# A change to a kernel

A Trainium2 kernel in raw Bass. Each change is traced through the code before it is run; then its result is given, and at the end why.

## The inputs

From the reference program:

~~~python
kernel_name = 'mk_seq_postln_d1_jaxref_r8_3568e0'
~~~

The reference program's inputs, by name, type and shape:

~~~text
L0_attn_x: float32 [2, 1024, 128]
L0_attn_Wq: float32 [128, 128]
L0_attn_bq: float32 [128]
L0_attn_Wk: float32 [128, 128]
L0_attn_bk: float32 [128]
L0_attn_Wv: float32 [128, 128]
L0_attn_bv: float32 [128]
L0_attn_Wo: float32 [128, 128]
L0_attn_bo: float32 [128]
L0_attn_Wpk: float32 [128, 128]
L0_attn_bpk: float32 [128]
L0_attn_Wpq: float32 [128, 128]
L0_attn_bpq: float32 [128]
L0_attn_rel_emb: float32 [128, 128]
L0_ffn_W1: float32 [8, 128, 256]
L0_ffn_b1: float32 [8, 256]
L0_ffn_W3: float32 [8, 128, 256]
L0_ffn_b3: float32 [8, 256]
L0_ffn_W2: float32 [8, 256, 128]
L0_ffn_b2: float32 [8, 128]
L0_ffn_Wg: float32 [128, 8]
L0_ffn_bg: float32 [8]
L0_ffn_Wf: float32 [128, 128]
L0_ffn_bf: float32 [128]
~~~

## The kernel

This version passes the check below. Parts that the changes do not touch are left out, as marked.

~~~python
import concourse.bass as bass
from concourse import mybir
from contextlib import ExitStack
F32 = mybir.dt.float32
BF16 = mybir.dt.bfloat16
F32R = mybir.dt.float32r
ALU = mybir.AluOpType
ACT = mybir.ActivationFunctionType
AX_X = mybir.AxisListType.X
B, T, D = 2, 1024, 128
H, DK = 16, 8
P = 128
NT = T // P
UNITS = B * H
# ... lines 15 to 18 left out
QH = 512
SCALE = 1.0 / 24.0 ** 0.5
LOW = -3.0e38
NE, HID = 8, 256
EPS = 1e-5
B_L, A_L, B_R, A_R, BASE_ROWS, M_ROW, T_ROWS = 48, 51, 54, 57, 60, 126, 128
# ... lines 25 to 28 left out
def head_mask(nc, pool, mask, sem, done):
    nc.gpsimd.memset(mask[:], 1.0).then_inc(sem, 1)
    pool.wait_ge(sem, done + 1)
    nc.gpsimd.affine_select(out=mask[:], in_=mask[:], compare_op=ALU.is_ge, fill=0.0, base=0,
                            pattern=[[-DK, H]], channel_multiplier=1).then_inc(sem, 1)
    pool.wait_ge(sem, done + 2)
    nc.gpsimd.affine_select(out=mask[:], in_=mask[:], compare_op=ALU.is_ge, fill=0.0, base=DK - 1,
                            pattern=[[DK, H]], channel_multiplier=-1).then_inc(sem, 1)
    pool.wait_ge(sem, done + 3)
def load_parts(sp, scratch, u, order, dst, done):
    if order is Q_ORDER:
        for r0, reps, part in ((0, 3, 0), (24, 2, 1), (40, 1, 2)):
            sp.dma_start(dst[r0:r0 + 8 * reps], bass.AP(scratch, (u * 3 + part) * DK * T,
                                                        [[0, reps], [T, DK], [1, T]])).then_inc(done, 16)
    else:
        for r0, parts in ((0, 3), (24, 2), (40, 1)):
            sides = [[0, 2]] if len(dst.shape) == 3 else []
            sp.dma_start(dst[r0:r0 + 8 * parts], bass.AP(scratch, u * 3 * DK * T,
                                                         [[T, parts * DK]] + sides + [[1, T]])).then_inc(done, 16)
def split_parts(keep):
    room = keep["probs"][:].rearrange("p n q -> p (n q)").bitcast(BF16)
    return room, [room[:, w * 3 * B * T:(w + 1) * 3 * B * T].rearrange("p (k t) -> p k t", k=3) for w in range(2)]
def store_parts(queue, scr, keep, which, b):
    parts = split_parts(keep)[1]
    for part in range(3):
# ... lines 54 to 59 stand in the diff
        def sb(name, shape, dt=F32):
            return ctx.enter_context(nc.sbuf_tensor(name, shape, dt))
        def sem(name):
            return ctx.enter_context(nc.semaphore(name))
# ... lines 64 to 68 left out
        xT = sb("xT", [P, B * T])
# ... lines 70 to 72 left out
        qk = sb("qk", [P, 2, B * T])
        rest = sb("rest", [P, 3, T])
# ... lines 75 to 79 left out
        ends = sb("ends", [P, 2, 2 * H])
        far = sb("far", [P, T])
        farparts = room[:, 6 * B * T:6 * B * T + 3 * T].rearrange("p (k t) -> p k t", k=3)
# ... lines 83 to 89 stand in the diff
        pe_bank, copied = sem("pe_bank"), sem("copied")
        first_part, rest_done, second_part = sem("first_part"), sem("rest_done"), sem("second_part")
# ... lines 92 to 98 left out
        block = ctx.enter_context(nc.Block())
# ... lines 100 to 102 left out
        def table_rows(queue, which, order, done):
            for r, part in enumerate(order):
# ... lines 105 to 134 left out
        def _(pool):
# ... lines 136 to 163 left out
            for half, bound in ((0, HALF), (1, HALF + S)):
# ... lines 165 to 168 left out
                pool.wait_ge(masks, 10 + half)
# ... lines 170 to 177 left out
            nc.gpsimd.memset(keep["kst"][:], 1.0).then_inc(rows_set, 1)
            pool.wait_ge(rows_set, 2)
            nc.gpsimd.memset(keep["qst"][0:ONES_ROWS], 1.0).then_inc(rows_set, 1)
            pool.wait_ge(rows_set, 3)
            nc.gpsimd.memset(keep["qst"][ONES_ROWS:T_ROWS], 0.0).then_inc(rows_set, 1)
# ... lines 183 to 186 left out
            for dst in (keep["kst"][B_R:B_R + 6, :, 0, :], keep["kst"][B_L:B_L + 6, :, 1, :],
                        keep["qst"][BASE_ROWS:ONES_ROWS, :, :]):
                rows = dst.shape[0]
                pool.dma_start(dst, zrow[0:rows, :].unsqueeze(1).to_broadcast([rows, 4, T])).then_inc(keep["rows_in"], 16)
# ... lines 191 to 315 left out
        def _(v):
# ... lines 317 to 321 left out
            def rest_parts(src, rem, out, done):
                step(nc.vector.tensor_tensor(rem, src, out[0], ALU.subtract))
                step(nc.vector.tensor_copy(out[1], rem))
                nc.vector.tensor_tensor(out[2], rem, out[1], ALU.subtract).then_inc(done, 1)
            def rest_of(c):
# ... lines 327 to 329 left out
                nc.vector.tensor_tensor(rest[:, c % 3, :], chunk_src(*CHUNKS[c]), chunk_part(*CHUNKS[c], 0),
                                        ALU.subtract).then_inc(rest_done, 1)
            def third(c):
                v.wait_ge(rest_done, c + 1)
                v.wait_ge(second_part, c + 1)
                nc.vector.tensor_tensor(chunk_part(*CHUNKS[c], 2), rest[:, c % 3, :], chunk_part(*CHUNKS[c], 1),
                                        ALU.subtract).then_inc(split, 1)
# ... lines 337 to 383 left out
def gate_part(nc, step, t, b, part, done):
# ... lines 385 to 389 left out
    if part == 0:
        step(nc.vector.tensor_reduce(gmax, logit, AX_X, ALU.max))
        nc.vector.tensor_tensor(logit, logit, gmax.unsqueeze(2).to_broadcast([P, NT, NE]), ALU.subtract).then_inc(done, 1)
# ... lines 393 to 411 left out
def up_weights(keep):
    w3, w1 = (keep["raw"][i][:].rearrange("p a t s -> p (a t s)").rearrange("p (e h) -> p e h", e=NE) for i in range(2))
    flat = lambda x, r: x.rearrange(r)[:, 0:NE * HID].rearrange("p (e h) -> p e h", e=NE)
    w3_hi = flat(keep["tab"][:].rearrange("p a h s -> p (a h s)").bitcast(F32R), "p f -> p f")
    w1_hi = flat(keep["rawqk"][:].rearrange("p a t -> p (a t)").bitcast(F32R), "p f -> p f")
    w3_lo = flat(keep["skew0"][:].bitcast(F32R), "p t c -> p (t c)")
    w1_lo = flat(keep["pskew0"][:].bitcast(F32R), "p a c -> p (a c)")
    return w3, w1, w3_hi, w1_hi, w3_lo, w1_lo
def attention(nc, a, scr, keep):
    ctx = ExitStack()
    with ctx:
        def sb(name, shape, dt=F32):
            return ctx.enter_context(nc.sbuf_tensor(name, shape, dt))
        def sem(name):
            return ctx.enter_context(nc.semaphore(name))
        ident, identb, swap = keep["ident"], keep["identb"], keep["swap"]
        tab = keep["tab"]
        qst, kst = ([keep[n][:, i] for i in range(4)] for n in ("qst", "kst"))
# ... lines 430 to 440 left out
        probs = keep["probs"]
# ... lines 442 to 444 left out
        mrow = sb("mrow", [2 * NT, P], BF16)
        pvs = [sb(f"pvs{i}", [P, QH]) for i in range(2)]
# ... lines 447 to 453 stand in the diff
        misc_b = misc[:].bitcast(BF16)
        zeroed = sem("zeroed")
# ... lines 456 to 462 left out
        nat_done, near_done, far_done = sem("nat_done"), sem("near_done"), sem("far_done")
# ... lines 464 to 466 left out
        t_done, exp_done = sem("t_done"), sem("exp_done")
# ... lines 468 to 473 left out
        def natural_pieces(t):
            lo, hi = near_cols(t)
            edge = t * P + HALF
            pieces = []
            for at, c0, c1, side in ((0, lo, edge, 0), (edge - lo, edge, hi, 1), (hi - lo, 0, lo, 0), (hi, hi, T, 1)):
                while c1 > c0:
                    n = min(c1 - c0, QH - at % QH)
                    if pieces and at % QH and pieces[-1][2:] == (c0, side):
# ... lines 482 to 486 left out
        def slots():
            return range(-SLOTS_BEFORE, UNITS + SLOTS_AFTER)
        def unit(u):
            return 0 <= u < UNITS
        def rel_count(u, kind):
            return 2 * (u - 1) + kind + 1
        LAG = 5
# ... lines 494 to 499 stand in the diff
        RAW_AT = {1: 0, 2: 1, 3: 2, 4: 3}
        EARLY = SLOTS_BEFORE
        PROJ_AT = {H + 2: ("context", 0), H + 3: ("project", 0), H + 4: ("context", 1), H + 5: ("project", 1),
                   H + 9: ("tokens", 0), H + 10: ("tokens", 1), H + 11: ("gates", 0)}
        ROOT_AT, NORM_AT, LOW_AT = H + 7, H + 8, H + 12
        mv, stats, rstd = keep["mv"], keep["stats"], keep["rstd"]
        x_hi, x_lo = keep["x_hi0"], keep["x_lo0"]
        p_done, p_copied, p_read = sem("p_done"), sem("p_copied"), sem("p_read")
# ... lines 508 to 514 stand in the diff
        def wait_projected(eng, s):
            if s - 1 in PROJ_AT:
# ... lines 517 to 523 left out
        block = ctx.enter_context(nc.Block())
        @block.sync
        def _(sp):
            sp.wait_ge(keep["parts_stored"][0], 16 * 6)
            for s in slots():
# ... lines 529 to 540 left out
                if unit(u):
# ... lines 542 to 547 left out
                    for kind, dst in enumerate((qst[i][A_L:A_L + 3], qst[i][A_R:A_R + 3], kst[i][B_L:B_L + 3, 0],
                                                kst[i][B_R:B_R + 3, 1])):
                        row = ((u // H) * 4 + kind) * H + u % H
                        sp.dma_start(dst, bass.AP(scr["far"], row * 3 * T, [[T, 3], [1, T]])).then_inc(done, 16)
                u = s + 1
                if unit(u):
# ... lines 554 to 564 left out
                    if u >= 2:
                        sp.wait_ge(near_done, NT * (u - 1))
                        sp.wait_ge(nat_done, NT * (u - 1))
# ... lines 568 to 577 left out
            w3, w1 = up_weights(keep)[0:2]
            for kind in range(2):
                sp.wait_ge(skew_out[kind], 16 * UNITS)
# ... lines 581 to 590 left out
        def _(pool):
# ... lines 592 to 620 left out
            for s in slots():
# ... lines 622 to 624 left out
                if NORM_AT <= s < NORM_AT + 2:
                    g = s - NORM_AT
                    pool.wait_ge(b0_inv, 1)
                    for i in range(4 * g, 4 * g + 4):
                        nc.gpsimd.tensor_scalar(keep["xb"][:, i, :], keep["xb"][:, i, :], mv[:, i, 0:1], rstd[:, i:i + 1],
                                                ALU.subtract, ALU.mult).then_inc(b0_norm, 1)
                if LOW_AT <= s < LOW_AT + 2:
                    g = s - LOW_AT
                    tiles = slice(4 * g, 4 * g + 4)
                    pool.wait_ge(p_done, len(PROJ_AT))
                    pool.wait_ge(p_copied, 4)
                    nc.gpsimd.tensor_tensor(x_lo[:, tiles, :], keep["ctx"][:, tiles, :], x_hi[:, tiles, :], ALU.subtract)\
                        .then_inc(keep["lo0_done"], 1)
                if s == BIAS_AT:
# ... lines 639 to 641 left out
                    nc.gpsimd.tensor_tensor(x, x, keep["bf"][:].unsqueeze(1).to_broadcast([P, NT, D]), ALU.add)\
                        .then_inc(keep["x1_bf0"], 1)
                if not unit(u):
                    if unit(s):
# ... lines 646 to 657 stand in the diff
                    if kind == 1 and unit(s):
                        set_v(s)
                    if u == 0:
                        continue
# ... lines 662 to 670 left out
                    nc.gpsimd.tensor_tensor(r[:, kind], r[:, kind], fix[:], ALU.subtract).then_inc(rel_done, 1)
        @block.tensor
        def _(pe):
            def natural(u, t):
# ... lines 675 to 685 left out
                if n >= 2:
                    pe.wait_ge(near_done, n - 1)
                    pe.wait_ge(far_done, n - 1)
                o, q, k = nat[t % 2], qst[u % 4], kst[u % 4]
                pk = pskew[u % 2]
                lo, hi = near_cols(t)
# ... lines 692 to 696 left out
                c, x = t * P - lo, HALF + t // 2 * 2 * S + HALF
# ... lines 698 to 708 left out
                                            start=False, stop=True, is_transpose=True, skip_group_check=True)
                last.then_inc(nat_done, 1)
# ... lines 711 to 724 stand in the diff
                n0, n1 = max(h0, (kt - 1) * P), min(h1, (kt + 2) * P)
                for side, c0, c1 in ((1, h0, min(h1, (kt - 1) * P)), (0, max(h0, (kt + 2) * P), h1)):
# ... lines 727 to 730 left out
                if n1 > n0:
                    for qt, x0 in ((kt - 1, 2 * P), (kt, P), (kt + 1, 0)):
                        c = qt * P
                        if h0 <= c < h1 and 0 <= qt < NT:
                            last = nc.tensor.matmul(o[:, c - h0:c - h0 + P], G[:, qt, x0:x0 + P],
                                                    ident[:], start=first, stop=True,
# ... lines 737 to 742 stand in the diff
                        natural(s, t)
                    if t == MT_AT and unit(s - 1):
# ... lines 745 to 749 left out
                        elif unit(s + 1):
# ... lines 751 to 758 left out
                    if t in PV_AT:
                        lag, g = PV_AT[t]
                        u = s - lag
                        if unit(u):
                            pe.wait_ge(exp_done, 16 * u + 4 * g + 4)
# ... lines 764 to 766 left out
                                pe.wait_ge(pv_copied, u)
                            for j in range(4):
# ... lines 769 to 774 stand in the diff
                        if unit(s + 2):
                            pe.wait_ge(raw_copied, 4 * (s + 2) + 4)
                        elif unit(s - 1):
# ... lines 778 to 783 left out
                    if t in RAW_AT and unit(s + 2):
                        u, r = s + 2, RAW_AT[t]
                        kind, half = r // 2, r % 2
# ... lines 787 to 802 left out
                if s in PROJ_AT:
                    kind, g = PROJ_AT[s]
                    pe.wait_ge(fin_step, 2 * (s - 2) + 1)
                    if kind == "context":
                        pe.wait_ge(fin_done, H)
                        for i in range(4):
                            last = nc.tensor.transpose(misc[:, i * P:(i + 1) * P], keep["ctx"][:, 4 * g + i, :], ident[:])
# ... lines 810 to 812 left out
                            last = nc.tensor.matmul(misc[:, i * P:(i + 1) * P], keep["ctx"][:, 4 * g + i, :],
                                                    keep["woT"][:], start=True, stop=True)
# ... lines 815 to 822 left out
                            last = nc.tensor.matmul(misc[:, i * NE:(i + 1) * NE], keep["ctx"][:, i, :], keep["wg"][:],
                                                    start=True, stop=True)
                    last.then_inc(p_done, 1)
        @block.scalar
        def _(act):
            for s in slots():
                for t in range(NT):
                    if t == MT_AT and unit(s - 1):
# ... lines 831 to 836 left out
                        act.dma_start(qst[u % 4][M_ROW:T_ROWS, :].rearrange("r (t c) -> r t c", c=P), mrow[:])\
                            .then_inc(m_rows, 16)
                    u, tiles = t_tiles(s, t)
                    for n in tiles:
                        g = 16 * u + n
                        act.wait_ge(t_done, g + 1)
                        if g == 0:
                            for b in range(B):
                                act.wait_ge(keep["parts_stored"][b], 16 * 6)
                            act.wait_ge(keep["far_stored"], 16)
# ... lines 847 to 853 stand in the diff
                        lo, hi = near_cols(i)
                        g = near[u % 2][:, i, lo - (i - 1) * P:hi - (i - 1) * P]
                        nc.scalar.activation(g, g, ACT.Identity, bias=m_hat[:, i:i + 1]).then_inc(sub_act, 1)
                    if t == PVS_AT and unit(s - 2):
# ... lines 858 to 862 left out
                    if t in RAW_AT and unit(s + 2):
                        u, r = s + 2, RAW_AT[t]
                        kind, half = r // 2, r % 2
# ... lines 866 to 868 left out
                        bank = (misc, tps[0], tps[1], pv)[r] if u < EARLY else misc
                        nc.scalar.activation(raw[u % 2][:, kind, 4 * half:4 * half + 4, :].rearrange("p t s -> p (t s)"),
                                             bank[:], ACT.Copy).then_inc(raw_copied, 1)
# ... lines 872 to 877 stand in the diff
                    if kind == "tokens":
                        nc.scalar.activation(x_hi[:, 4 * g:4 * g + 4, :].rearrange("p t d -> p (t d)"), misc[:], ACT.Copy)
# ... lines 880 to 882 left out
        def _(v):
# ... lines 884 to 886 left out
            for kind, (mask, col) in enumerate(((keep["cmask"], S - 1), (keep["pmask"], 0))):
# ... lines 888 to 895 left out
                nc.vector.tensor_tensor(r[:, kind], r[:, kind], tmp, ALU.subtract).then_inc(rel_early, 1)
# ... lines 897 to 915 left out
                nc.vector.tensor_tensor(keep["ctx"][:, b * NT:(b + 1) * NT, h * DK:(h + 1) * DK],
                                        csum[:, :, 0:DK], crec[:].unsqueeze(2).to_broadcast([P, NT, DK]),
                                        ALU.mult).then_inc(fin_done, 1)
            for s in slots():
                for t in range(NT):
                    if unit(s):
                        u = s
                        v.wait_ge(nat_done, NT * u + t + 1)
# ... lines 924 to 929 left out
                        lo, hi = near_cols(t)
                        x0 = lo - (t - 1) * P
                        x1 = x0 + hi - lo
                        nc.vector.tensor_tensor_reduce(out=near[u % 2][:, t, x0:x1], in0=nat[t % 2][:, 0:hi - lo],
                                                       in1=skew[u % 2][:, t, x0:x1], scale=1.0, scalar=LOW,
                                                       op0=ALU.add, op1=ALU.max,
                                                       accum_out=st[:, t, 0:1]).then_inc(near_done, 1)
                        nc.vector.reduce_max(st[:, t, 1:2], nat[t % 2][:, hi - lo:T], AX_X).then_inc(far_done, 1)
# ... lines 938 to 952 left out
                    for part in GATE_AT.get((s, t), ()):
                        if part == 0:
                            v.wait_ge(p_read, p_before(UNITS, ("project", "gates")))
                        if part == 1:
                            v.wait_ge(g0_exp, 1)
                        if part == 2:
                            v.wait_ge(rel_done, rel_count(UNITS - 1, 1))
# ... lines 960 to 962 left out
                    if s == UNITS and t == 3:
                        w3, w1, w3_hi, w1_hi = up_weights(keep)[0:4]
                        v.wait_ge(keep["w_in2"], 32)
# ... lines 966 to 971 stand in the diff
                            v.wait_ge(m_hat_done, u + 1)
                        for i in SUB_AT[t]:
                            lo, hi = near_cols(i)
                            g = near[u % 2][:, i, lo - (i - 1) * P:hi - (i - 1) * P]
                            nc.vector.tensor_scalar(g, g, m_hat[:, i:i + 1], None, ALU.add).then_inc(sub_done, 1)
                if unit(s):
                    v.wait_ge(near_done, NT * (s + 1))
                    v.wait_ge(far_done, NT * (s + 1))
# ... lines 980 to 1002 left out
def ffn(nc, a, scr, keep, out):
    ctx = ExitStack()
    NTOK = B * NT
    GROUPS = NTOK // 4
    PAIRS = 3
    with ctx:
        def sb(name, shape, dt=F32):
            return ctx.enter_context(nc.sbuf_tensor(name, shape, dt))
        def sem(name):
            return ctx.enter_context(nc.semaphore(name))
        ident = keep["ident"]
        w3_hi, w1_hi, w3_lo, w1_lo = up_weights(keep)[2:6]
        x_hi, x_lo = ([keep[n + "0"], sb(n + "1", [P, NT, P], F32R)] for n in ("x_hi", "x_lo"))
# ... lines 1016 to 1026 left out
        stats, mv, rstd, logit, epsc = (keep[n] for n in ("stats", "mv", "rstd", "logit", "epsc"))
# ... lines 1028 to 1032 left out
        h3b = [sb(f"h3b{i}", [P, QH]) for i in range(2)]
        hg = [sb(f"hg{i}", [P, 2, QH]) for i in range(2)]
        hf = [sb(f"hf{i}", [P, 2, QH]) for i in range(2)]
        h_hi, h_lo = (sb(n, [P, PAIRS, 2, QH], F32R) for n in ("h_hi", "h_lo"))
# ... lines 1037 to 1043 stand in the diff
        w2_in = [sem(f"w2_in{i}") for i in range(2)]
        w2_hi_done, w2_lo_done = sem("w2_hi_done"), sem("w2_lo_done")
# ... lines 1046 to 1048 left out
        st_done, x_lo_rest = sem("st_done"), sem("x_lo_rest")
        x1T, x1T_c, lg, lgc = sem("x1T"), sem("x1T_c"), sem("lg"), sem("lgc")
# ... lines 1051 to 1057 stand in the diff
        od_act, od_pool, od_last, stored = (sem(n) for n in ("od_act", "od_pool", "od_last", "stored"))
        block = ctx.enter_context(nc.Block())
# ... lines 1060 to 1065 stand in the diff
            for e in (0, 1, 2, 3, 4, NE, 5, 6, 7):
                entries.append((g, e, PER_GROUP * g + (14 if e == NE else 2 * e + DOWN_LAG)))
        ENTRY = {(g, e): k for k, (g, e, _) in enumerate(entries)}
# ... lines 1069 to 1081 left out
        def reused(eng, pair):
            if pair >= PAIRS:
# ... lines 1084 to 1100 stand in the diff
            return halves[g // HALF_G][:, i:i + 4, :]
        def tile1(g, i):
            return 4 * (g - HALF_G) + i
        @block.sync
        def _(sp):
            w2v = a["L0_ffn_W2"].rearrange("e (c p) o -> p e c o", p=P)
            for i in range(2):
                part = slice(i * NE // 2, (i + 1) * NE // 2)
                sp.dma_start(w2[:, part], w2v[:, part]).then_inc(w2_in[i], 16)
            def weights(g):
                half = g % HALF_G
                if g >= HALF_G:
                    sp.wait_ge(mixed, NE * (g - HALF_G + 1))
                for e0, e1, done in ((0, 2, g_first[half]), (2, NE, g_rest[half])):
                    src = bass.AP(scr["gates"], ((g // HALF_G) * NE + e0) * NT * P + 4 * half * P,
                                  [[0, P], [NT * P, e1 - e0], [1, QH]])
                    sp.dma_start(weight[:, NE * half + e0:NE * half + e1, :], src).then_inc(done, 16)
# ... lines 1118 to 1138 left out
        def _(pool):
            def low(n):
                wait_high(pool, n)
                if n // 2 < LAST // 2:
                    pool.wait_ge(hfd, n // 2 + 1)
# ... lines 1144 to 1146 left out
                nc.gpsimd.tensor_tensor(h_lo[:, pair % PAIRS, c, :], hf[pair % 2][:, c, :], h_hi[:, pair % PAIRS, c, :],
                                        ALU.subtract).then_inc(lod, 1)
# ... lines 1149 to 1153 left out
            for m in range(LAST):
                low(m)
                if m in LOW_M:
# ... lines 1157 to 1159 left out
                    nc.gpsimd.tensor_tensor(group(x_lo, g), xT[:, i:i + 4, :], group(x_hi, g), ALU.subtract).then_inc(x_lo_rest, 1)
# ... lines 1161 to 1166 left out
            for i in range(NT, NT + 4):
                nc.gpsimd.tensor_scalar(y[:, i, :], y[:, i, :], mv[:, i, 0:1], rstd[:, i:i + 1],
                                        ALU.subtract, ALU.mult).then_inc(od_pool, 1)
        @block.tensor
        def _(pe):
# ... lines 1172 to 1181 left out
            def down_entry(k):
# ... lines 1183 to 1191 left out
                else:
# ... lines 1193 to 1195 left out
                    hi, lo = h_hi[:, pair % PAIRS], h_lo[:, pair % PAIRS]
# ... lines 1197 to 1215 left out
            pe.wait_ge(keep["w_hi_done"], 2)
            pe.wait_ge(keep["w_lo_done"], 2)
            pe.wait_ge(keep["lo0_done"], 2)
            for n, (g, e, c) in enumerate(units):
# ... lines 1220 to 1222 left out
                if n in GWT_AT:
                    b = GWT_AT[n]
# ... lines 1225 to 1228 left out
                        pe.wait_ge(lgc, 1)
                    nc.tensor.transpose(ps[SIDE][0:NT * NE, 0:P], gwx[:, b].rearrange("p e t -> p (e t)"), ident[:])\
# ... lines 1231 to 1236 stand in the diff
                        else:
                            pe.wait_ge(hgd, (j - UP) // 2 + 1)
                    o, cols = ps[j % UP], slice(c * P, (c + 1) * P)
                    nc.tensor.matmul(o[:], w_h[:, e, cols], x_h, start=True, stop=False)
                    nc.tensor.matmul(o[:], w_l[:, e, cols], x_h, start=False, stop=False)
                    nc.tensor.matmul(o[:], w_h[:, e, cols], x_l, start=False, stop=True).then_inc(up, 1)
# ... lines 1243 to 1286 left out
        def _(act):
            def flat(x):
                return x.rearrange("p t d -> p (t d)")
            def silu_high(pair):
                act.wait_ge(hgd, 2 * pair + 2)
                reused(act, pair)
                nc.scalar.activation(h_hi[:, pair % PAIRS], hg[pair % 2][:], ACT.Silu).then_inc(hid, 1)
            def silu_full(pair):
                if pair >= 2:
                    act.wait_ge(lod, 2 * (pair - 1))
                nc.scalar.activation(hf[pair % 2][:], hg[pair % 2][:], ACT.Silu).then_inc(hfd, 1)
            def silu_last(c):
                pair = LAST // 2
                act.wait_ge(hgd, 2 * pair + c + 1)
                if c == 0:
                    reused(act, pair)
                nc.scalar.activation(h_hi[:, pair % PAIRS, c, :], hg[pair % 2][:, c, :], ACT.Silu).then_inc(last_hi, 1)
# ... lines 1304 to 1310 stand in the diff
                    b = GWT_AT[n]
                    act.wait_ge(gwTd, b + 1)
                    nc.scalar.activation(gwT[b][:], ps[SIDE][0:NT * NE, 0:P], ACT.Copy).then_inc(gwTc, 1)
                act.wait_ge(up, 2 * n + 1)
                if n >= 2:
                    act.wait_ge(hgd, n - 1)
                nc.scalar.activation(h3b[n % 2][:], ps[2 * n % UP][:], ACT.Identity, bias=b3[:, e, c:c + 1])\
                    .then_inc(h3c, 1)
                if n in CONTEXT_AT:
# ... lines 1320 to 1322 left out
                    nc.scalar.activation(flat(xT[:, i:i + 4, :]), ps[SIDE][:], ACT.Copy).then_inc(ctxT_c, 1)
                if n in TOKENS_AT:
# ... lines 1325 to 1328 left out
                    nc.scalar.activation(flat(xT[:, i:i + 4, :]), ps[SIDE][:], ACT.Copy).then_inc(x1T_c, 1)
# ... lines 1330 to 1333 left out
                if n == ROOT_AT:
                    act.wait_ge(rs, 2)
                    nc.scalar.activation(rstd[:, NT:NTOK], mv[:, NT:NTOK, 1], ACT.Sqrt, bias=epsc[:]).then_inc(rt, 1)
                if n == NORM_AT:
                    act.wait_ge(rr, 1)
                if NORM_AT <= n < NORM_AT + 4:
                    for i in range(NT + 2 * (n - NORM_AT), NT + 2 * (n - NORM_AT) + 2):
                        nc.scalar.activation(x1[:, i, :], y[:, i, :], ACT.Identity, bias=nmr[:, i:i + 1],
                                             scale=rstd[:, i:i + 1]).then_inc(x1_done, 1)
                if n == GATES_AT + 2:
                    act.wait_ge(glog, 1)
                    nc.scalar.activation(gate[:, NT:NTOK, :], logit[:, NT:NTOK, :], ACT.Exp).then_inc(gexp, 1)
# ... lines 1346 to 1351 left out
            nc.scalar.activation(rstd[:, 0:i], mv[:, 0:i, 1], ACT.Sqrt, bias=epsc[:]).then_inc(rt2, 1)
            act.wait_ge(rr2, 1)
            for j in range(NT):
                nc.scalar.activation(y[:, j, :], y[:, j, :], ACT.Identity, bias=nmr[:, j:j + 1],
                                     scale=rstd[:, j:j + 1]).then_inc(od_act, 1)
            act.wait_ge(rs2, GROUPS)
            nc.scalar.activation(rstd[:, i:NTOK], mv[:, i:NTOK, 1], ACT.Sqrt, bias=epsc[:]).then_inc(rt2, 1)
        @block.vector
        def _(v):
# ... lines 1361 to 1378 left out
            def output(g, bank):
                v.wait_ge(fin, g + 1)
                if g == 0:
                    v.wait_ge(keep["x1_bf0"], 1)
# ... lines 1383 to 1386 left out
            def weigh(k):
# ... lines 1388 to 1391 left out
                half, use = g % HALF_G, g // HALF_G + 1
                v.wait_ge(g_first[half] if e < 2 else g_rest[half], 16 * use)
# ... lines 1394 to 1396 left out
                nc.vector.tensor_tensor(dst, ps[DOWN[k % 2]][:], weight[:, NE * half + e, :], ALU.mult).then_inc(mixed, 1)
# ... lines 1398 to 1414 left out
            for n, (g, e, c) in enumerate(units):
                v.wait_ge(h3c, n + 1)
                v.wait_ge(up, 2 * n + 2)
                if n >= 4:
                    v.wait_ge(hid, n // 2 - 1)
                    v.wait_ge(hfd, n // 2 - 1)
                nc.vector.scalar_tensor_tensor(out=hg[n // 2 % 2][:, c, :], in0=ps[(2 * n + 1) % UP][:], scalar=b1[:, e, c:c + 1],
                                               in1=h3b[n % 2][:], op0=ALU.add, op1=ALU.mult).then_inc(hgd, 1)
                if n < 4:
                    half = slice((n % 2) * NE // 2, (n % 2 + 1) * NE // 2)
                    if n < 2:
                        v.wait_ge(w2_in[n], 16)
                        nc.vector.tensor_copy(w2_hi[:, half], w2[:, half]).then_inc(w2_hi_done, 1)
                    else:
                        v.wait_ge(w2_hi_done, n - 1)
                        nc.vector.tensor_tensor(w2_lo[:, half], w2[:, half], w2_hi[:, half], ALU.subtract).then_inc(w2_lo_done, 1)
# ... lines 1431 to 1482 left out
            for i in range(NTOK - 4, NTOK):
                nc.vector.tensor_scalar(y[:, i, :], y[:, i, :], mv[:, i, 0:1], rstd[:, i:i + 1],
                                        ALU.subtract, ALU.mult).then_inc(od_last, 1)
# ... lines 1486 to 1489 left out
def build(nc, a, out):
    scr = {
        "qparts": nc.dram_tensor("qparts", [UNITS, 3, DK, T], BF16, kind="Internal"),
        "kparts": nc.dram_tensor("kparts", [UNITS, 3, DK, T], BF16, kind="Internal"),
        "far": nc.dram_tensor("far_rows", [P, 3, T], BF16, kind="Internal"),
        "tab": nc.dram_tensor("pos_parts", [3, P, 2 * S], BF16, kind="Internal"),
        "gates": nc.dram_tensor("gates_by_expert", [B, NT * NE, P], F32, kind="Internal"),
        "ring": nc.dram_tensor("skew_ring", [2, 2, NT * P, 2 * S], F32, kind="Internal"),
# ... lines 1498 to 1504 stand in the diff
                                ("v", [P, B * NT, D], F32),
                                ("ctx", [P, B * NT, D], F32)):
            keep[name] = ctx.enter_context(nc.sbuf_tensor(name, shape, dt))
        keep["probs"] = ctx.enter_context(nc.sbuf_tensor("probs", [P, 16, QH], F32))
        keep["tab"] = ctx.enter_context(nc.sbuf_tensor("tab", [P, 2, H, S], BF16))
        keep["rawqk"] = ctx.enter_context(nc.sbuf_tensor("rawqk", [P, 4, T], BF16))
        keep["raw"] = [ctx.enter_context(nc.sbuf_tensor(f"raw{i}", [P, 2, NT, S], F32)) for i in range(2)]
        keep["skew0"] = ctx.enter_context(nc.sbuf_tensor("skew0", [P, NT, NEAR], F32))
        keep["pskew0"] = ctx.enter_context(nc.sbuf_tensor("pskew0", [P, 2, 2 * (HALF + NT // 2 * S)], F32))
        for name, shape in (("b1", [P, NE, 2]), ("b3", [P, NE, 2]), ("wg", [P, NE]), ("bg", [P, NE])):
            keep[name] = ctx.enter_context(nc.sbuf_tensor(name, shape, F32))
        NTOK = B * NT
        for name, shape in (("stats", [P, NTOK, 6]), ("mv", [P, NTOK, 2]), ("rstd", [P, NTOK]), ("epsc", [P, 1]),
# ... lines 1518 to 1520 left out
            keep[name] = ctx.enter_context(nc.sbuf_tensor(name, shape, F32))
# ... lines 1522 to 1528 stand in the diff
            keep["qst"] = stacks.enter_context(nc.sbuf_tensor("qst", [T_ROWS, 4, T], BF16))
            keep["kst"] = stacks.enter_context(nc.sbuf_tensor("kst", [T_ROWS, 4, 2, T], BF16))
            for n, name in enumerate(("rawq", "rawk")):
                keep[name] = [keep["rawqk"][:, 2 * n + i, :] for i in range(2)]
            keep["parts_stored"] = [stacks.enter_context(nc.semaphore(f"parts_stored{b}")) for b in range(B)]
            keep["far_stored"] = stacks.enter_context(nc.semaphore("far_stored"))
            keep["rows_in"] = stacks.enter_context(nc.semaphore("rows_in"))
            keep["raw_in"] = [stacks.enter_context(nc.semaphore(f"raw_in{i}")) for i in range(2)]
# ... lines 1537 to 1552 left out
~~~

## The check

Each version is built for the chip and then run in the instruction-level simulator with its race detector on. The run must end, and the outputs must be finite and agree with the reference within bounds. A version can fail by a data race, a semaphore race, a deadlock, NaN or inf, wrong values, a read of memory that it has not written, or a refusal by the build. The simulator fills memory that was never written with NaN and refuses most reads of bytes that still belong to an earlier tile.

## Change 1, to the kernel above

~~~diff
--- before.py
+++ after.py
@@ -54,6 +54,8 @@
         dst = bass.AP(scr[("qparts", "kparts")[which]], (b * H * 3 + part) * DK * T,
                       [[3 * DK * T, H], [T, DK], [1, T]])
         queue.dma_start(dst, parts[which][:, part, b * T:(b + 1) * T]).then_inc(keep["parts_stored"][b], 16)
+def score_halves(keep):
+    return [n[:, c * QH:(c + 1) * QH] for n in keep["nat"] for c in range(2)]
 def prologue(nc, a, scr, keep):
     ctx = ExitStack()
     with ctx:
@@ -83,7 +85,7 @@
         zrow = room[0:6, 6 * B * T + 3 * T:6 * B * T + 4 * T]
         zeros = sb("zeros", [P, S])
         hmask = sb("hmask", [P, H])
-        ps = [ctx.enter_context(nc.psum_tensor(f"pp{i}", [P, QH], F32)) for i in range(8)]
+        ps = score_halves(keep) + [ctx.enter_context(nc.psum_tensor(f"pp{i}", [P, QH], F32)) for i in range(4)]
         x_in, w_in, b_in, brow_in = sem("x_in"), sem("w_in"), sem("b_in"), sem("brow_in")
         masks, turned = sem("masks"), sem("turned")
         ident_ready, zero_ready = sem("ident_ready"), sem("zero_ready")
@@ -447,7 +449,8 @@
         m_hat = sb("m_hat", [P, NT])
         csum = sb("csum", [P, NT, DK + 1])
         crec = sb("crec", [P, NT])
-        nat = [ctx.enter_context(nc.psum_tensor(f"nat{i}", [P, T], F32)) for i in range(2)]
+        warm = sb("warm_silu", [P, 1])
+        nat = keep["nat"]
         tps = [ctx.enter_context(nc.psum_tensor(f"tps{i}", [P, QH], F32)) for i in range(2)]
         pv = ctx.enter_context(nc.psum_tensor("pv", [P, QH], F32))
         misc = ctx.enter_context(nc.psum_tensor("misc", [P, QH], F32))
@@ -494,6 +497,13 @@
         def t_tiles(s, t):
             u, i = (s - 1, t - LAG) if t >= LAG else (s - 2, t + NT - LAG)
             return (u, (2 * i, 2 * i + 1)) if unit(u) else (u, ())
+        DRAIN = 16 * (UNITS - 2) + 2 * (NT - LAG)
+        UP_AT = {4: 0, 5: 1}
+        def score_bank(g):
+            if g < DRAIN or (g - DRAIN) % 4 < 2:
+                return tps[g % 2][:]
+            c = (g - DRAIN) % 4 - 2
+            return nat[1][:, c * QH:(c + 1) * QH]
         PV_AT = {7: (1, 0), 1: (2, 1), 3: (2, 2), 5: (2, 3)}
         PVS_AT, FIN_AT = 5, 6
         MT_AT = 1
@@ -508,7 +518,7 @@
         xb0_done, b0_stat, b0_var, b0_inv, b0_norm = (
             sem(n) for n in ("xb0_done", "b0_stat", "b0_var", "b0_inv", "b0_norm"))
         b0_step, later_set, g0_logit, g0_exp = (sem(n) for n in ("b0_step", "later_set", "g0_logit", "g0_exp"))
-        GATE_AT = {(H + 12, 6): (0,), (H + 14, 4): (1,), (UNITS, 4): (2, 3), (UNITS, 5): (4, 5), (UNITS, 7): (6, 7)}
+        GATE_AT = {(H + 12, 6): (0,), (H + 14, 4): (1,), (UNITS, 6): (2, 3), (UNITS, 7): (4, 5), (UNITS + 1, 2): (6, 7)}
         GATE_EXP, BIAS_AT = (H + 13, 2), H + 14
         def p_before(s, kinds):
             return sum(1 for k in PROJ_AT if k < s and PROJ_AT[k][0] in kinds)
@@ -646,12 +656,6 @@
                         set_v(s)
                     if s == UNITS:
                         add_bias(1, xb_done)
-                        w3, w1, w3_hi, w1_hi, w3_lo, w1_lo = up_weights(keep)
-                        pool.wait_ge(near_done, NT * (UNITS - 1))
-                        pool.wait_ge(nat_done, NT * (UNITS - 1))
-                        for n, (w, hi, lo) in enumerate(((w3, w3_hi, w3_lo), (w1, w1_hi, w1_lo))):
-                            pool.wait_ge(keep["w_hi_done"], n + 1)
-                            nc.gpsimd.tensor_tensor(lo, w, hi, ALU.subtract).then_inc(keep["w_lo_done"], 1)
                     continue
                 r = raw[u % 2]
                 for kind in range(2):
@@ -711,14 +715,19 @@
             def transposed(u, n):
                 kt, half = n // 2, n % 2
                 g = 16 * u + n
-                if g >= 2:
+                if g >= DRAIN + 4:
+                    pe.wait_ge(exp_done, g - 3)
+                elif g >= DRAIN + 2:
+                    pe.wait_ge(near_done, NT * UNITS)
+                    pe.wait_ge(far_done, NT * UNITS)
+                elif g >= 2:
                     pe.wait_ge(exp_done, g - 1)
                 elif g == 0:
                     pe.wait_ge(raw_copied, 4 * EARLY)
                 pe.wait_ge(sub_done, ON_DVE * u + min(ON_DVE, kt + 2))
                 if kt + 2 > ON_DVE:
                     pe.wait_ge(sub_act, (NT - ON_DVE) * u + min(NT, kt + 2) - ON_DVE)
-                o, q, k = tps[n % 2], qst[u % 4], kst[u % 4]
+                o, q, k = score_bank(g), qst[u % 4], kst[u % 4]
                 G = near[u % 2]
                 h0, h1 = half * QH, (half + 1) * QH
                 first, last = True, None
@@ -737,6 +746,22 @@
                                                     is_transpose=True, skip_group_check=True)
                             first = False
                 last.then_inc(t_done, 1)
+            w3_hi, w1_hi, w3_lo, w1_lo = up_weights(keep)[2:6]
+            def up_products(n):
+                if n == 0:
+                    pe.wait_ge(near_done, NT * UNITS)
+                    pe.wait_ge(far_done, NT * UNITS)
+                    pe.wait_ge(keep["lo0_done"], 2)
+                    pe.wait_ge(keep["w_hi_done"], 2)
+                    pe.wait_ge(keep["w_lo_done"], 2)
+                else:
+                    pe.wait_ge(exp_done, 16 * UNITS)
+                x_h, x_l = x_hi[:, 0:4, :], x_lo[:, 0:4, :]
+                for half, w_h, w_l in ((0, w3_hi, w3_lo), (1, w1_hi, w1_lo)):
+                    o, cols = nat[n][:, half * QH:(half + 1) * QH], slice(n * P, (n + 1) * P)
+                    nc.tensor.matmul(o, w_h[:, 0, cols], x_h, start=True, stop=False)
+                    nc.tensor.matmul(o, w_l[:, 0, cols], x_h, start=False, stop=False)
+                    nc.tensor.matmul(o, w_h[:, 0, cols], x_l, start=False, stop=True).then_inc(keep["up"], 1)
             for s in slots():
                 for t in range(NT):
                     if unit(s):
@@ -769,6 +794,8 @@
                                 last = nc.tensor.matmul(pv[32 * j:32 * j + 32, :], vst[u % 2][:, 2 * g + j // 2, :],
                                                         probs[:, 4 * g + j, :], start=g == 0, stop=g == 3)
                             last.then_inc(pv_done, 1)
+                    if s == UNITS + 1 and t in UP_AT:
+                        up_products(UP_AT[t])
                     if t == FIN_AT and unit(s - 2):
                         u = s - 2
                         pe.wait_ge(pv_copied, u + 1)
@@ -847,7 +874,7 @@
                             act.wait_ge(keep["rows_in"], 16 * 3)
                         if u >= 1:
                             act.wait_ge(pv_done, 4 * (u - 1) + n // 4 + 1)
-                        nc.scalar.activation(probs[:, n, :], tps[n % 2][:], ACT.Exp, scale=SCALE).then_inc(exp_done, 1)
+                        nc.scalar.activation(probs[:, n, :], score_bank(g), ACT.Exp, scale=SCALE).then_inc(exp_done, 1)
                     if t in SUB_ACT and unit(s - 1):
                         u, i = s - 1, SUB_ACT[t]
                         act.wait_ge(m_hat_done, u + 1)
@@ -872,6 +899,8 @@
                     if (s, t) == GATE_EXP:
                         act.wait_ge(g0_logit, 1)
                         nc.scalar.activation(keep["gate"][:, 0:NT, :], keep["logit"][:, 0:NT, :], ACT.Exp).then_inc(g0_exp, 1)
+                    if s == UNITS + 1 and t == PVS_AT:
+                        nc.scalar.activation(warm[:], keep["epsc"][:], ACT.Silu)
                 if s in PROJ_AT and PROJ_AT[s][0] in ("context", "tokens"):
                     kind, g = PROJ_AT[s]
                     act.wait_ge(p_done, p_before(s, ("context", "project", "tokens")) + 1)
@@ -966,6 +995,11 @@
                         v.wait_ge(raw_done, 4 * UNITS)
                         for hi, w in ((w3_hi, w3), (w1_hi, w1)):
                             nc.vector.tensor_copy(hi, w).then_inc(keep["w_hi_done"], 1)
+                    if s == UNITS and t in (4, 5):
+                        w, hi, lo = up_weights(keep)[t - 4::2]
+                        v.wait_ge(nat_done, NT * (UNITS - 1))
+                        v.wait_ge(keep["w_hi_done"], t - 3)
+                        nc.vector.tensor_tensor(lo, w, hi, ALU.subtract).then_inc(keep["w_lo_done"], 1)
                     if t in SUB_AT and unit(s - 1):
                         u = s - 1
                         if t == 0:
@@ -1037,7 +1071,7 @@
         gated = [sb(f"gated{i}", [P, QH]) for i in range(2)]
         weight = keep["probs"]
         warm = sb("warm", [P, 1])
-        ps = [ctx.enter_context(nc.psum_tensor(f"pf{i}", [P, QH], F32)) for i in range(8)]
+        ps = score_halves(keep) + [ctx.enter_context(nc.psum_tensor(f"pf{i}", [P, QH], F32)) for i in range(4)]
         UP = 5
         DOWN, SIDE = (5, 6), 7
         w_gate, b_up = keep["w_gate"], keep["b_up"]
@@ -1051,7 +1085,8 @@
         glog, gexp, gwd, gwTd, gwTc, bd = (sem(n) for n in ("glog", "gexp", "gwd", "gwTd", "gwTc", "bd"))
         g_out = sem("g_out")
         g_first, g_rest = ([sem(f"{n}{i}") for i in range(2)] for n in ("g_first", "g_rest"))
-        up, h3c, hgd, hfd = (sem(n) for n in ("up", "h3c", "hgd", "hfd"))
+        up = keep["up"]
+        h3c, hgd, hfd = (sem(n) for n in ("h3c", "hgd", "hfd"))
         hid, lod, last_hi, last_f, lo_last = (sem(n) for n in ("hid", "lod", "last_hi", "last_f", "lo_last"))
         down, mixed, added = sem("down"), sem("mixed"), sem("added")
         fin, fy, rs2, rt2, rr2 = (sem(n) for n in ("fin", "fy", "rs2", "rt2", "rr2"))
@@ -1060,6 +1095,7 @@
         units = [(g, e, c) for g in range(GROUPS) for e in range(NE) for c in range(2)]
         PER_GROUP = 2 * NE
         LAST = len(units) - 1
+        DONE_BEFORE = 2
         DOWN_LAG = 5
         entries = []
         for g in range(GROUPS):
@@ -1084,17 +1120,17 @@
                 g, e, _ = units[2 * (pair - PAIRS)]
                 eng.wait_ge(down, ENTRY[g, e] + 1)
         HALF_G = GROUPS // B
-        GWT_AT = {0: 0, 30: 1}
+        GWT_AT = {0: 0, 32: 1}
         CONTEXT_AT = {1: 2, 2: 3}
         PROJECT_AT = {3: 2, 5: 3}
         RESIDUAL_AT = {4: 2, 6: 3}
         STATS_AT, MEANS_AT = {5: 2, 7: 3}, {6: 2, 8: 3}
         ROOT_AT, NORM_AT = 9, 11
         TOKENS_AT = {14: 2, 17: 3}
-        LOW_M, BIAS_M = {11: 2, 14: 3}, 16
+        LOW_M, BIAS_M = {11: 2, 14: 3}, 40
         GATES_AT = 19
         GATE_PARTS = {20: 0, 22: 1, 23: 2, 24: 3, 25: 4, 26: 5, 27: 6, 28: 7}
-        FINAL_AT = {32: 0, 40: 1, 55: 2}
+        FINAL_AT = {33: 0, 40: 1, 55: 2}
         OUT_AT, OUT_STATS_AT, OUT_MEANS_AT = ({n + i: g for n, g in FINAL_AT.items()} for i in (1, 2, 3))
         def group(halves, g):
             i = 4 * (g % HALF_G)
@@ -1231,6 +1267,8 @@
                         .then_inc(gwTd, 1)
                 x_h, x_l = group(x_hi, g), group(x_lo, g)
                 for j, w_h, w_l in ((2 * n, w3_hi, w3_lo), (2 * n + 1, w1_hi, w1_lo)):
+                    if n < DONE_BEFORE:
+                        continue
                     if j >= UP:
                         if (j - UP) % 2 == 0:
                             pe.wait_ge(h3c, (j - UP) // 2 + 1)
@@ -1304,7 +1342,6 @@
                 if c == 0:
                     act.wait_ge(lod, 2 * (pair - 1))
                 nc.scalar.activation(hf[pair % 2][:, c, :], hg[pair % 2][:, c, :], ACT.Silu).then_inc(last_f, 1)
-            nc.scalar.activation(warm[:], epsc[:], ACT.Silu)
             act.wait_ge(b_up, 32)
             for n, (g, e, c) in enumerate(units):
                 if n in GWT_AT:
@@ -1498,7 +1535,7 @@
     }
     ctx = ExitStack()
     with ctx:
-        keep = {}
+        keep = {"nat": [ctx.enter_context(nc.psum_tensor(f"nat{i}", [P, T], F32)) for i in range(2)]}
         for name, shape, dt in (("ident", [P, P], F32), ("swap", [P, P], F32), ("identb", [P, P], BF16), ("cmask", [P, S], F32),
                                 ("pmask", [P, S], F32), ("woT", [P, P], F32), ("bo_row", [P, D], F32),
                                 ("xb", [P, B * NT, D], F32),
@@ -1522,7 +1559,7 @@
         for name in ("x_hi0", "x_lo0"):
             keep[name] = ctx.enter_context(nc.sbuf_tensor(name, [P, NT, P], F32R))
         for name in ("w_in2", "w_gate", "b_up", "w_hi_done", "w_lo_done", "lo0_done", "gw0_done", "bf_in", "wf_in", "b2_in",
-                     "x1_bf0"):
+                     "x1_bf0", "up"):
             keep[name] = ctx.enter_context(nc.semaphore(name))
         stacks = ExitStack()
         with stacks:
~~~

### Trace

1. The diff, in order:
- `score_halves(keep)`: four [P, 512] slices of `keep["nat"]`.
- Prologue `ps`: four nat halves plus four new banks, instead of eight.
- Attention: `nat` from `keep`, and a new SBUF `warm_silu` [P,1].
- `DRAIN`, `UP_AT`, `score_bank`: late score tiles rotate over `tps` and the halves of `nat[1]`.
- `GATE_AT`: parts 2 to 7 move later, up to slot 33, t=2.
- Pool: the `w_lo` block is removed.
- PE: new waits in `transposed`, `o = score_bank(g)`, `up_products` at slot 33, t=4 and 5.
- ACT: exp reads `score_bank(g)`; a Silu warm-up in slot 33.
- DVE: computes w3_lo and w1_lo in slot 32, t=4 and 5.
- ffn: `ps`, `up` from `keep`, `DONE_BEFORE = 2`, `GWT_AT` 30 to 32, `BIAS_M` 16 to 40, `FINAL_AT` 32 to 33, warm-up removed.
- build: `keep` allocates `nat` and semaphore `up`.

2. PSUM space. Each nat is [P,1024] F32, 4 KiB, two banks, so both take four. Prologue adds 4 banks for a total of 8. Attention adds tps 2, pv 1, misc 1, again 8. ffn adds 4, again 8. The Trainium skill gives eight 2 KiB banks per partition. `keep` is created with `nat` before `prologue` uses it. Each slice of 512 columns is exactly one bank, since nat is allocated first. Uses such as `ps[..][:]` and `ps[SIDE][0:NT * NE, 0:P]` slice an AP, as `room[...]` is already sliced. This fits.

3. `DRAIN` = 16*30 + 2*3 = 486. `t_tiles(31, 7)` gives unit 30, tiles 4 and 5, so g=485 is the last tile issued in slot 31. `t_tiles(32, 0)` gives unit 30, tiles 6 and 7, so g=486 and 487. From 486 on, no `natural` is issued by PE, because `natural(s, t)` needs unit(s). Bank map: 486 tps[0], 487 tps[1], 488 nat[1] low, 489 nat[1] high, 490 tps[0], 491 tps[1], and so on. The end: 508 low, 509 high, 510 tps[0], 511 tps[1].

4. Is each rotated bank free when written? g=486 takes `exp_done >= 485`, which covers tile 484, the last in tps[0]. g=487 needs 486, covering 485 in tps[1]. g=488 and 489 wait `near_done` and `far_done` 256, so every DVE read of nat has completed; tile 488 has no earlier exp user there. g=490 waits `exp_done >= 487`, covering tile 486. A middle one, g=500: (14)%4=2, nat[1] low, waits 497, covering tile 496, where (10)%4=2, same bank. g=511 waits 508, covering 507, tps[1]. ACT reads the same `score_bank(g)` after `t_done >= g + 1`, with g = 16*u + n on both sides. Closed by the line `pe.wait_ge(exp_done, g - 3)`.

5. Can the 256 wait at g=488 close a cycle? PE is in slot 32, t=1. DVE's last near and far reductions are in slot 31, and need `nat_done` 256, issued by PE in slot 31. Work for units 29 and 30 that DVE has in slot 31 is fed by PE instructions of slot 31 or earlier. No printed wait there needs slot 32. ACT's exp for unit 30 needs `pv_done` of unit 29, issued in slots 30 and 31. No cycle is found.

6. `up_products(0)`, slot 33, t=4, writes both halves of nat[0]. Last readers are the DVE reductions, covered by 256 and 256. No score tile uses nat[0]. `up_products(1)`, t=5, writes nat[1] after `exp_done >= 512`. Is that reachable? Tiles 14 and 15 of unit 31 are issued by `t_tiles(33, 4)`, before t=5. Their exp needs `pv_done >= 4*30+3+1` = 124, unit 30's g=3, issued in slot 32, t=5. The PV of slot 33, t=5 waits for the same 512. So it is reachable. Slot 33 exists, because FIN for unit 31 already runs at s-2 = 31.

7. Operands of `up_products`. x_hi and x_lo for tiles 0 to 3 are ready at `lo0_done` 2, raised by Pool in slots 28 and 29 after `p_copied` 4. w3_hi and w1_hi are ready at `w_hi_done` 2, and the lows at `w_lo_done` 2. The column slice n*P matches units[0] = (0,0,0) and units[1] = (0,0,1). Each bank gets start True, False, False; by the Trainium skill the first clears the bank's bits and the rest add. Since each half is its own bank, the two groups do not disturb each other.

8. The lows on DVE. `up_weights(keep)[t - 4::2]` at t=4 gives indices 0, 2, 4: w3, w3_hi, w3_lo. At t=5 it gives 1, 3, 5: w1, w1_hi, w1_lo. The waits are `w_hi_done` 1 and 2, so the same-engine read after write of hi carries a semaphore, as the Trainium skill asks of VectorE. The loads of w are covered by `w_in2` 32 at t=3. Both inputs are SBUF tensors starting at partition 0.

9. Pool's removed `near_done` 248 wait: is skew0 still being read? w3_lo lies in skew0, whose last reader is DVE at unit 30. DVE itself has passed `v.wait_ge(near_done, NT * (s + 1))` = 256 at the end of slot 31. w1_lo lies in pskew0, read by PE in `natural` of unit 30, covered by `nat_done >= 248`. Unit 31 uses the index-1 buffers. The removed block's two increments on `w_lo_done` are replaced by exactly two. PE's wait in slot 33 depends on DVE slot 32, t=5, which needs nothing PE issues after slot 33, t=4. Closed.

10. `GATE_AT`: the order of parts 0 to 7 is kept, all on DVE, ending at (33, 2), which the loop reaches. Their rel_done wait is unchanged. The scratch lines of `gate_part` are left out, so aliasing is not examined.

11. Warm-up: ACT writes `warm`, which nobody reads, from `keep["epsc"]`. The writer of epsc is in left-out lines; the old ffn read the same name. All exps of unit 31 precede t=5 on ACT, so this does not delay them in queue order.

12. ffn counts. `up` enters at 4, from two products times two halves. PE skips j=0 to 3, then j=4 raises it to 5. ACT waits `2*n + 1`: 1 for n=0, reading ps[0] = nat[0] low; DVE waits 2, reading ps[1]. For n=1: 3 and 4, on ps[2] and ps[3] = nat[1] halves. j=5 reuses ps[0] after `h3c >= 1`. Only n=0 and 1 skip, and they have no j >= 5, so no reuse wait is lost. `up` has no second owner, since ffn takes `keep["up"]`.

13. `GWT_AT` 32 with `FINAL_AT` 33: PE and ACT both test `n in GWT_AT`, and the order transpose, then final for group 0 stays. Gate parts end at n=28, before 32. Group 2's first down entry sits at 32+5 = 37, after ACT's copy at 32, so the gates store and `weights(2)` can finish; its `mixed >= 8` is group 0's. No cycle. The OUT slots become 34, 35, 36, clear of 40. Some of the SIDE bank waits for these are left out.

14. `BIAS_M` = 40: Pool adds the bias to the second half of x1. The first user is output for group 2 at OUT_AT 56. Pool at m=40 to 47 needs only units up to about 49, so a DVE wait at 56 can be met. The token transposes at 14 and 17 are earlier, so delaying the add leaves more room. The exact wait line is left out.

15. Weighing: every bank handover and count resolves. The riskiest new access is PE writing nat[1] while score tiles still rotate there, closed by `exp_done, 16 * UNITS` for the products and `exp_done, g - 3` for the tiles. Residual doubt lies in the left-out SIDE bank, gate scratch and epsc lines. The forecast is that the version passes.

Verdict before the run: it passes the check (chance of passing: 87 in 100).

### Result

The version passed the check. It also gave the right result on a Trainium2 chip.

## Why change 1 passed

A near version read memory that it had not written, or went out of bounds:

~~~text
RuntimeError: Attempt to read data for psum tensor pf0 (id: 15) accessed memory that's potentially conflicting with
  - nat0 (line 451, 
~~~

From that version to this one:

~~~diff
--- before.py
+++ after.py
@@ -55,4 +55,6 @@
                       [[3 * DK * T, H], [T, DK], [1, T]])
         queue.dma_start(dst, parts[which][:, part, b * T:(b + 1) * T]).then_inc(keep["parts_stored"][b], 16)
+def score_halves(keep):
+    return [n[:, c * QH:(c + 1) * QH] for n in keep["nat"] for c in range(2)]
 def prologue(nc, a, scr, keep):
     ctx = ExitStack()
@@ -84,5 +86,5 @@
         zeros = sb("zeros", [P, S])
         hmask = sb("hmask", [P, H])
-        ps = [ctx.enter_context(nc.psum_tensor(f"pp{i}", [P, QH], F32)) for i in range(8)]
+        ps = score_halves(keep) + [ctx.enter_context(nc.psum_tensor(f"pp{i}", [P, QH], F32)) for i in range(4)]
         x_in, w_in, b_in, brow_in = sem("x_in"), sem("w_in"), sem("b_in"), sem("brow_in")
         masks, turned = sem("masks"), sem("turned")
@@ -449,5 +451,5 @@
         crec = sb("crec", [P, NT])
         warm = sb("warm_silu", [P, 1])
-        nat = [ctx.enter_context(nc.psum_tensor(f"nat{i}", [P, T], F32)) for i in range(2)]
+        nat = keep["nat"]
         tps = [ctx.enter_context(nc.psum_tensor(f"tps{i}", [P, QH], F32)) for i in range(2)]
         pv = ctx.enter_context(nc.psum_tensor("pv", [P, QH], F32))
@@ -1070,5 +1072,5 @@
         weight = keep["probs"]
         warm = sb("warm", [P, 1])
-        ps = [ctx.enter_context(nc.psum_tensor(f"pf{i}", [P, QH], F32)) for i in range(8)]
+        ps = score_halves(keep) + [ctx.enter_context(nc.psum_tensor(f"pf{i}", [P, QH], F32)) for i in range(4)]
         UP = 5
         DOWN, SIDE = (5, 6), 7
@@ -1534,5 +1536,5 @@
     ctx = ExitStack()
     with ctx:
-        keep = {}
+        keep = {"nat": [ctx.enter_context(nc.psum_tensor(f"nat{i}", [P, T], F32)) for i in range(2)]}
         for name, shape, dt in (("ident", [P, P], F32), ("swap", [P, P], F32), ("identb", [P, P], BF16), ("cmask", [P, S], F32),
                                 ("pmask", [P, S], F32), ("woT", [P, P], F32), ("bo_row", [P, D], F32),
~~~

The easiest place to break is the handover of products between `attention` and `ffn`. `up_products` writes four results into the halves of `nat[0]` and `nat[1]`. With `DONE_BEFORE = 2`, `ffn` issues no matmul for those four. ACT and DVE then read them as `ps[0]` to `ps[3]`.

What keeps this right is `ps = score_halves(keep) + ...` in `ffn`, together with `nat = keep["nat"]` and the allocation of `nat` in `build`. Writer and reader then use the same live tensors, in the same order: `nat[n]` low and high are `ps[2 * n]` and `ps[2 * n + 1]`.

The near version allocated `nat` inside `attention` and eight new `pf` tensors in `ffn`. Nothing wrote `pf0` there before its first read, likely ACT's `ps[2 * n % UP][:]` at n=0. The message says exactly that a read of `pf0` met memory still tied to `nat0`. The deciding rule is the checker's: it refuses most reads of bytes through a tensor other than the one they still belong to, even if the new tensor sits on the same banks. The check statement and the message give it; no skill page does. What the near version would do on a chip was not run.

The counts agree too: `keep["up"]` enters `ffn` at 4, and ACT and DVE wait for 1 to 4 for the first two units.

The trace in hindsight. Steps 2 and 12 decide it: `nat` is allocated in `keep`, and `ps[0]` to `ps[3]` are its halves when `ffn` reads them. Step 15 instead ranks the `nat[1]` rotation as the riskiest access; the near run shows that tensor ownership across the scopes was the sharper one.

Step 2 is false in a detail: "`ps[SIDE][0:NT * NE, 0:P]` slice an AP". `SIDE` is 7 and `score_halves` gives only entries 0 to 3, so `ps[7]` is the tensor `pf3`.

The other numbers recount correctly, among them `DRAIN` 486, tile 500 waiting for 497, and `pv_done` 124. Steps 10, 11, 13 and 14 rested partly on left-out lines: gate scratch, the writer of `epsc`, SIDE waits and the bias wait. The pass settles these for the check.

To carry over. When work moves to an earlier scope and a later scope reads its result, check that both use one tensor allocated outside both scopes, with the same index order, and that the semaphore count carried over matches the products skipped.
